# A change to a kernel

A Trainium2 kernel in Tile. Each change is traced through the code before it is run; then its result is given, and at the end why.

## The inputs

The reference program's inputs, by name, type and shape:

~~~text
x: float32 [4, 128, 96, 96]
L0_conv_in_proj_w: float32 [512, 32]
L0_conv_in_proj_b: float32 [512]
L0_conv_dw_w: float32 [256, 1, 5]
L0_conv_ssm_in_w: float32 [32, 256]
L0_conv_ssm_delta_w: float32 [32, 256]
L0_conv_ssm_delta_b: float32 [32]
L0_conv_ssm_b_w: float32 [32, 256]
L0_conv_ssm_b_b: float32 [32]
L0_conv_ssm_c_w: float32 [32, 256]
L0_conv_ssm_c_b: float32 [32]
L0_conv_ssm_d: float32 [32]
L0_conv_ssm_out_w: float32 [256, 32]
L0_conv_mix_w: float32 [256, 64]
L0_conv_mix_b: float32 [256]
L0_conv_out_proj_w: float32 [128, 256]
L0_conv_out_proj_b: float32 [128]
L0_conv_fuse_w: float32 [128, 512]
L0_conv_fuse_b: float32 [128]
~~~

## The kernel

This version passes the check below. Parts that the changes do not touch are left out, as marked.

~~~python
from contextlib import ExitStack
import concourse.bass as bass
import concourse.tile as tile
from concourse import mybir
from concourse._compat import with_exitstack
from concourse.masks import make_identity
F32 = mybir.dt.float32
I32 = mybir.dt.int32
AF = mybir.ActivationFunctionType
ALU = mybir.AluOpType
P = 128
B, DIM, HH, WW = 4, 128, 96, 96
L = HH * WW
HID, MH, K = 256, 32, 5
GN_GROUPS, GN_EPS = 32, 1e-5
DMIN, DMAX = 0.999, 0.9999
MID, HALF = 0.99945, 0.00044998
PAD = K // 2
R = 4
LN = 16
NS = HH // LN
N = LN * WW // R
M = WW // R
LAG = 6
UB = 8
NP = NS * R
# ... lines 27 to 36 left out
):
    nc = tc.nc
    wp = ctx.enter_context(tc.tile_pool(name="weights", bufs=1))
    big = ctx.enter_context(tc.tile_pool(name="big", bufs=1))
    sp = ctx.enter_context(tc.tile_pool(name="stats", bufs=2))
    ps = ctx.enter_context(tc.tile_pool(name="psum", bufs=1, space=bass.MemoryType.PSUM))
    dp = ctx.enter_context(tc.tile_pool(name="kept", bufs=1, space=bass.MemoryType.DRAM))
    acc = big.tile([P, HH, R, M], F32, name="acc")
    accf = acc.rearrange("p h r m -> p (h r m)")
    x_in = [big.tile([P, R, N + 1], F32, name=f"x_in{s}") for s in range(2)]
# ... lines 47 to 49 left out
        for order, dirs in (("V", ((0, 2), (1, 3))), ("H", ((2, 0), (3, 1))))
    ]
    units = []
    for ph, (b, order, dirs) in enumerate(phases):
        for st in range(NS):
# ... lines 55 to 70 left out
    NU = len(units)
    psum = ps.tile([P, 8, 512], F32, name="psum")
    SSM, TAPS, PROJ = 0, 0, (4, 5)
    FRONT = (7, 6, 2, 3)
    GATE = {True: (6, 4, 5, 7), False: (4, 7, 6, 5)}
    def plan(with_front):
        return (PROJ, FRONT[:2]) if with_front else (FRONT[:2], PROJ)
    def bank(i):
        return psum[:, i, :]
    def mm(o, col, lhsT, rhs, start, stop):
        r = slice(32 * col, 32 * col + 32)
        nc.tensor.matmul(o[r, : rhs.shape[-1]], lhsT, rhs, start=start, stop=stop,
                         skip_group_check=True)
    gmeans = wp.tile([P, 2, P], F32, name="gmean")
# ... lines 85 to 87 left out
    for base, step, mult in ((0, -per, 1), (per - 1, per, -1)):
# ... lines 89 to 97 left out
    for e in range(2):
        nc.gpsimd.tensor_copy(gmeans[:, 1, bass.ts(e, 64)], gmeans[:, 0, bass.ts(1 - e, 64)])
    gmask = wp.tile([P, 4], F32, name="gmask")
    nc.gpsimd.memset(gmask, 1.0)
    for base, step, mult in ((0, -MH, 1), (MH - 1, MH, -1)):
        nc.gpsimd.affine_select(
            out=gmask,
            in_=gmask,
# ... lines 106 to 111 left out
    SC = 384
    NSC = L // SC
    stats, free = {}, [FRONT[1]]
    def stats_of(b):
        if b not in stats:
            stats[b] = sp.tile([P, NSC, 6], F32, tag="bn", name=f"bn_{b}")
        return stats[b]
    def product(o, lhsT, rhs):
        for c in range(4):
            mm(o, c, lhsT[:, 32 * c : 32 * c + 32], rhs, True, True)
    def stats_finish(b):
        mv = sp.tile([P, 2], F32, tag="mv", name=f"mv_{b}")
        nc.vector.bn_aggr(mv, stats[b].rearrange("p c s -> p (c s)"))
        yield
        pm = bank(free[0])
        product(pm[:, 0:1], gmean, mv[:, 0:1])
        mean = sp.tile([P, 1], F32, tag="mean", name=f"mean_{b}")
        nc.vector.tensor_copy(mean, pm[:, 0:1])
        dev = sp.tile([P, 1], F32, tag="dev", name=f"dev_{b}")
        nc.vector.tensor_sub(dev, mv[:, 0:1], mean)
        ex = sp.tile([P, 1], F32, tag="ex", name=f"ex_{b}")
        nc.vector.scalar_tensor_tensor(ex, dev, dev, mv[:, 1:2], ALU.mult, ALU.add)
        gm4 = sp.tile([P, 4], F32, tag="gm4", name=f"gm4_{b}")
        nc.vector.tensor_scalar_mul(gm4, gmask, mean)
        yield
        pv = bank(free[0])
        for e in range(2):
            product(pv[:, e : e + 1], gmeans[:, e, :], ex)
        var = sp.tile([P, 2], F32, tag="var", name=f"var_{b}")
        nc.vector.tensor_scalar_add(var, pv[:, 0:2], GN_EPS)
        inv = sp.tile([P, 2], F32, tag="inv", name=f"inv_{b}")
        if b == b0:
            std = sp.tile([P, 2], F32, tag="err", name="std")
            nc.scalar.activation(std, var, AF.Sqrt)
            nc.scalar.activation(first_table, std[:, 0:1], AF.Silu)
            nc.vector.reciprocal(inv, std)
        else:
            bits = inv.bitcast(I32)
            nc.vector.tensor_single_scalar(bits, var.bitcast(I32), 1, ALU.logical_shift_right)
            nc.vector.tensor_scalar(bits, bits, -1.0, float(0x5F3759DF), ALU.mult, ALU.add)
            err = sp.tile([P, 2], F32, tag="err", name=f"err_{b}")
            for turn in range(3):
                if turn:
                    yield
                nc.gpsimd.tensor_mul(err, inv, inv)
                nc.gpsimd.tensor_mul(err, err, var)
                nc.gpsimd.tensor_scalar(err, err, -0.5, 1.5, ALU.mult, ALU.add)
                nc.gpsimd.tensor_mul(inv, inv, err)
        yield
        wns = sp.tile([P, 2, P], F32, tag="wn", name=f"wn_{b}")
        for e in range(2):
            nc.vector.tensor_scalar_mul(wns[:, e, :], w_in[:, e, :], inv[:, e : e + 1])
        wn = wns[:, 0, :]
        bn = sp.tile([P, 8], F32, tag="bnorm", name=f"bnorm_{b}")
        stats[b] = (wns, bn)
        yield
        pb = bank(free[0])
        product(pb[:, 0:4], wn, gm4)
        if b == b0:
            for g in range(4):
                for q in range(R):
                    mm(pb[:, 4 + g : 5 + g], q, wn[0:32, 32 * g : 32 * g + 32], mean[0:32, :], True, True)
            nc.vector.tensor_sub(bn, b_in, pb[:, 0:8])
        else:
            nc.vector.tensor_sub(bn[:, 0:4], b_in[:, 0:4], pb[:, 0:4])
            spread = sp.tile([P, 4], F32, tag="spread", name=f"spread_{b}")
            shift = sp.tile([P, 1], F32, tag="shift", name=f"shift_{b}")
            nc.vector.tensor_copy(shift, pb[:, 0:1])
            nc.vector.tensor_scalar_mul(spread, gmask, shift)
            yield
            pq = bank(free[0])
            for q in range(R):
                mm(pq[:, 0:4], q, id32, spread, True, True)
            nc.vector.tensor_sub(bn[:, 4:8], b_in[:, 4:8], pq[:, 0:4])
        nc.vector.tensor_scalar_mul(bn[:, 2:4], bn[:, 2:4], 0.5)
    def half(s):
        return slice(64 * s, 64 * s + 64)
    def fresh(step):
        return step * UB < NU and step % NS < NS // 2
    def load_front(step, s, r, q):
        if fresh(step):
            un = units[step * UB + s]
            nc.sync.dma_start(
                x_in[s][r, q, :], xs[un["b"], un["lay"], r, q, bass.ds(un["st"] * N, N + 1)]
            )
    def gate_at(un):
        return (un["p"] + PAD) % R, (un["p"] + PAD) // R
    def mirror(n):
        return None if n % NP < NP // 2 else NP - 1 - n % NP
    def load_gate(i):
        if i < NU and mirror(i // 2) is None:
            un = units[i]
            q, _ = gate_at(un)
            nc.sync.dma_start(
                x_in[un["s"]][half(1 - un["s"]), q, :],
                xs[un["b"], un["lay"], half(1 - un["s"]), q, bass.ds(un["st"] * N, N + 1)],
            )
    def load(src, name, queue=nc.sync):
        t = wp.tile(list(src.shape), F32, tag=name, name=name)
        queue.dma_start(t, src)
        return t
    def load_x(chunks):
        for c, n in chunks:
            nc.sync.dma_start(accf[:, bass.ds(c * SC, n * SC)], xr[b0, :, bass.ds(c * SC, n * SC)])
            for e in range(c, c + n):
                nc.vector.bn_stats(stats_of(b0)[:, e, :], accf[:, bass.ts(e, SC)])
    b0 = phases[0][0]
    mid = wp.tile([P, 1], F32, name="mid")
    nc.gpsimd.memset(mid, MID)
    first_table = wp.tile([P, 1], F32, name="first_table")
    nc.gpsimd.memset(first_table, 1.0)
    nc.scalar.activation(first_table, first_table, AF.Sqrt)
    w_small = load(small, "small", nc.scalar)
    load_x([(0, 1), (1, 1), (2, 1), (3, 2), (5, 2), (7, 3), (10, 4), (14, 4), (18, 4), (22, 2)])
    w_out_fuse = load(fuse, "fuse")
    w_main = load(main, "main")
    for s in range(2):
        load_front(0, s, half(s), slice(0, R))
    for i in range(UB):
        load_gate(i)
    w_dw = w_small[:, 0:64].rearrange("p (s g m) -> p s g m", s=2, g=4)
    b_in, w_tap, b_proj = w_small[:, 64:72], w_small[:, 72:77], w_small[:, 77:79]
    d_sb, b_mix, b_out, b_fuse = (w_small[:, a:b] for a, b in ((79, 80), (80, 82), (82, 83), (83, 84)))
    w_out = w_out_fuse[:, 0:HID]
    w_fuse = w_out_fuse[:, HID : HID + 4 * P].rearrange("p (d c) -> p d c", d=4)
    w_mix = w_out_fuse[:, HID + 4 * P :].rearrange("p (j c) -> p j c", j=2)
    w_in, w_proj = (
        w_main[:, bass.ts(e, HID)].rearrange("p (j c) -> p j c", j=2) for e in range(2)
    )
    w_so = w_main[:, bass.ts(2, HID)]
    def less_of(p):
        return 1 if p < 2 else 0
    def less_rows(s, p):
        low = 64 * ((less_of(p) + s + 1) % 2)
        return slice(low, low + 64)
    band = wp.tile([P, 2, R, 4, 32], F32, name="band")
    less = wp.tile([P, R, 4, 32], F32, name="less")
    w_fin = wp.tile([P, 4, 2, P], F32, name="w_fin")
    b_fin = wp.tile([P, 1], F32, name="b_fin")
    id32 = wp.tile([P, 32], F32, name="id32")
    ident = wp.tile([P, P], F32, name="ident")
    make_identity(nc, ident)
    for q in range(R):
        r = slice(32 * q, 32 * q + 32)
        nc.gpsimd.tensor_copy(id32[r, :], ident[r, r])
    for s in range(2):
        for p in range(R):
            for k in range(2):
                r, to = slice(0, P), band[:, s, p]
                if k == less_of(p):
                    r, to = less_rows(s, p), less[:, p]
                m = R * k - p + R - 1
                shape = [r.stop - r.start, 4, 32]
                nc.gpsimd.tensor_mul(
                    to[r],
                    id32[r].unsqueeze(1).broadcast_to(shape),
                    w_dw[r, s, :, m : m + 1].broadcast_to(shape),
# ... lines 269 to 273 left out
    wk = ctx.enter_context(tc.tile_pool(name="work", bufs=2))
    gates = [wk.tile([P, 2, 2, N], F32, tag=f"gate{e}", bufs=1, name=f"gate{e}") for e in range(2)]
    kept = [
        [dp.tile([P, 2, 2, N], F32, tag=f"kept{e}_{m}", name=f"kept{e}_{m}") for m in range(NP // 2 - 2)]
# ... lines 278 to 280 left out
    def chunks_of(t):
        un = units[2 * t]
        b, k = un["b"] + 1, t % R
        if un["order"] == "V" and b < B and k > 1:
            return [(b, un["st"] * R + 2 * (k - 2) + e) for e in range(2)]
        return []
    def load_chunks(t):
        for b, c in chunks_of(t):
            chunks[b, c] = wk.tile([P, SC], F32, tag="xs", bufs=4, name=f"xs_{b}_{c}")
            nc.sync.dma_start(chunks[b, c], xr[b, :, bass.ts(c, SC)])
    def stats_chunks(t):
        for b, c in chunks_of(t):
            nc.vector.bn_stats(stats_of(b)[:, c, :], chunks.pop((b, c)))
    sils = {}
    kept_sil = [
        [
            [
                dp.tile([P, 2, 2, N + 1], F32, tag=f"sil{e}_{st}_{g}", name=f"sil{e}_{st}_{g}")
# ... lines 299 to 303 left out
    ]
    def front(i, banks):
        for _ in front_parts(i, banks):
            pass
    def front_parts(i, banks, half=False):
        step, g = divmod(i, R)
        if step * UB >= NU:
            return
        st = step % NS
# ... lines 313 to 317 left out
        elif g == 0 and fresh(step):
            sils[step] = wk.tile([P, 2, 2, 4, N + 1], F32, tag="sil", name=f"sil_{step}")
# ... lines 320 to 324 left out
        after_front(step, g)
    def edges(step, g, j, engine):
        sil = sils[step]
        if j == 0:
            for s in range(2):
                engine.memset(sil[64 * s : 64 * s + 64, s, 0, g, 0:1], 0.0)
        elif g < 2:
            engine.memset(sil[:, :, 1, g, 0:1], 0.0)
    def after_front(step, g):
        for s in range(2):
            load_front(step + 1, s, slice(64 * s + 32, 64 * s + 64), slice(g, g + 1))
        if g == R - 1:
            for s in range(2):
                load_front(step + 1, s, slice(64 * s, 64 * s + 32), slice(0, R))
        if step % NS < NS // 2 - 1:
            to_keep.append((step, g))
        if step > 1:
            keep_silu(1)
    to_keep = []
    def keep_silu(n):
        for step, g in to_keep[:n]:
            nc.sync.dma_start(kept_sil[step // NS % 2][step % NS][g], sils[step][:, :, :, g, :])
        del to_keep[:n]
    def load_silu(step, gs):
        if 0 in gs:
            sils[step] = wk.tile([P, 2, 2, 4, N + 1], F32, tag="sil", name=f"sil_{step}")
        for g in gs:
            nc.sync.dma_start(
                sils[step][:, :, :, g, :], kept_sil[step // NS % 2][NS - 1 - step % NS][g]
            )
    def in_proj(step, g, s, j, bk):
        wn = stats[units[step * UB]["b"]][0]
        r = slice(64 * s + 32 * j, 64 * s + 32 * j + 32)
        for c in range(4):
            m, q = (c, g) if j else (g, R - 1 - c if s else c)
            mm(bank(bk), c, wn[r, s, 32 * m : 32 * m + 32], x_in[s][r, q, :], True, True)
    def silu(step, g, s, j, bk):
        bn = stats[units[step * UB]["b"]][1]
        nc.scalar.activation(
            sils[step][:, s, j, g, :],
            bank(bk)[:, : N + 1],
            AF.Silu,
            bias=bn[:, 1:2] if j else bn[:, 4 + g : 5 + g],
        )
    def compute_front(step, g, banks, half=False):
        parts = [(s, j) for s in range(2) for j in range(2)]
        for s, j in parts:
            in_proj(step, g, s, j, banks[2 * s + j])
        yield
        for s, j in parts:
            silu(step, g, s, j, banks[2 * s + j])
            if half and (s, j) == (0, 1):
                yield
    def gate(bi, s, j, to):
        un = units[bi]
        q, off = gate_at(un)
        r = slice(64 * (1 - s) + 32 * j, 64 * (1 - s) + 32 * j + 32)
        nc.tensor.matmul(bank(to)[:, :N], stats[un["b"]][0][r, s, :], x_in[s][r, q, off : off + N],
                         start=True, stop=True)
    turning = (6, 0, 2)
    def ssm(bi, s):
        k = bi - NU + 8 + s
        return turning[k % 3] if bi >= NU - 8 else SSM + 2 * s
    def out_of(bi, s, j):
        z = tbs[bi]
        r = slice(64 * j + 32 * s, 64 * j + 32 * s + 32)
        nc.tensor.matmul(bank(ssm(bi, s) + j)[:, :N], w_so[r, bass.ts(j, P)], z[r, :],
                         start=bi not in seeded, stop=True, skip_group_check=True)
    seeded = set()
    def under(bi, s):
        seeded.add(bi)
        nc.scalar.copy(psum[:, ssm(bi, s) : ssm(bi, s) + 2, :N], us[bi][:, s])
    def sigmoids(bi, to):
        bn = stats[units[bi]["b"]][1]
        n = bi // 2
        gv = gates[n % 2]
        for s in range(2):
            for j in (1, 0) if s and to == GATE[False] else (0, 1):
                nc.scalar.activation(
                    gv[:, s, j, :],
                    bank(to[2 * s + j])[:, :N],
                    AF.Tanh,
                    bias=bn[:, 2 + j : 3 + j],
                    scale=0.5,
                )
            load_gate(bi + s + UB)
        if n % NP < NP // 2 - 2:
            nc.sync.dma_start(kept[n // NP % 2][n % NP], gv)
    old_gates = {}
    def load_kept(n):
        m = mirror(n)
        if n < NU // 2 - R and m is not None and m < NP // 2 - 2:
            old_gates[n] = gates[m % 2]
            nc.sync.dma_start(old_gates[n], kept[n // NP % 2][m])
    def load_last(t):
        n = NU // 2 - R
        if t == n:
            lasts.append(wk.tile([P, 2, 2, 4, N + 1], F32, tag="sil", name="last_gates"))
        for e in ((0, 1), (), (2,), (3,))[t - n]:
            old_gates[n + e] = lasts[0][:, :, :, e, :N]
            nc.sync.dma_start(old_gates[n + e], kept[n // NP % 2][mirror(n + e)])
    lasts = []
    def gates_and_out(bi, with_front):
        to = GATE[with_front] if bi else (4, 5, 7, 6)
        if bi == 0:
            for s in range(2):
                for j in range(2):
                    out_of(bi, s, j)
            for s in range(2):
                for j in range(2):
                    gate(bi, s, j, to[2 * s + j])
            sigmoids(bi, to)
            return
        gate(bi, 0, 0, to[0])
        gate(bi, 0, 1, to[1])
        if with_front:
            gate(bi, 1, 0, to[2])
            out_of(bi, 1, 0)
            out_of(bi, 0, 0)
            out_of(bi, 0, 1)
            out_of(bi, 1, 1)
            gate(bi, 1, 1, to[3])
        else:
            out_of(bi, 1, 0)
            gate(bi, 1, 0, to[2])
            out_of(bi, 1, 1)
            out_of(bi, 0, 1)
            out_of(bi, 0, 0)
            gate(bi, 1, 1, to[3])
        sigmoids(bi, to)
    def gating(bi, s):
        v = units[bi + s]["v"] = us[bi][:, s]
        m = mirror(bi // 2)
        if m is None:
            g = gates[bi // 2 % 2][:, s]
        else:
            g = old_gates.get(bi // 2, gates[m % 2])[:, 1 - s, :, ::-1]
        pz = psum[:, ssm(bi, s) : ssm(bi, s) + 2, :N]
        if bi == 0 and s == 0:
            for e in range(2):
                pe = psum[:, SSM + 2 * e : SSM + 2 * e + 2, :N]
                nc.vector.tensor_add(pe, pe, us[bi][:, e])
        elif bi and bi not in seeded:
            nc.vector.tensor_add(pz, pz, v)
        nc.vector.scalar_tensor_tensor(v, g, 1.0, pz, ALU.add, ALU.mult)
    us = {}
    def columns(step, sil, k):
        if fresh(step):
            return sil[..., k : k + N]
        return sil[..., 1 - k : 1 - k + N][..., ::-1]
    def blocks(step):
        return [sils[step][:, s if fresh(step) else 1 - s, 0] for s in range(2)]
    def conv(i, banks):
        step, p = units[i]["step"], units[i]["p"]
        sil, k, b0 = blocks(step), less_of(p), min(banks)
        for s in range(2):
            for g in range(4):
                mm(bank(b0 + s), g, band[:, s, p, g, :], columns(step, sil[s][:, g, :], 1 - k),
                   True, False)
    def conv_less(i, banks):
        step, p = units[i]["step"], units[i]["p"]
        sil, k, b0 = blocks(step), less_of(p), min(banks)
        for g in range(4):
            for s in range(2):
                r = less_rows(s, p)
                mm(bank(b0 + s), g, less[r, p, g, :], columns(step, sil[s][r, g, :], k),
                   False, True)
        if banks == PROJ:
            for s in range(2):
                nc.scalar.copy(us[i][:, s, 0, :], bank(b0 + s)[:, :N])
        else:
            nc.scalar.copy(us[i][:, :, 0, :], psum[:, b0 : b0 + 2, :N])
    def new_u(i):
        us[i] = wk.tile([P, 2, 2, N], F32, tag="u", bufs=LAG + 2, name=f"u_{units[i]['id']}")
    def taps(i, ks, first=None):
        un = units[i]
        step = un["step"]
        sil = sils[step][:, :, 1] if fresh(step) else sils[step][:, ::-1, 1, ::-1]
        part = psum[:, TAPS : TAPS + 2, :N]
        for k in ks:
            off, q = divmod(un["p"] + k, R)
            src = columns(step, sil[:, :, q, :], off)
            if k == 0 and first:
                first.tensor_scalar_mul(part, src, w_tap[:, 0:1])
            elif k == 0:
                nc.scalar.activation(part, src, AF.Copy, scale=w_tap[:, 0:1])
            else:
                nc.vector.scalar_tensor_tensor(
                    us[i][:, :, 1, :] if k == K - 1 else part,
                    src,
                    w_tap[:, k : k + 1],
                    part,
                    ALU.mult,
                    ALU.add,
                )
    scans, tbs, tms = {}, {}, {}
    qb, qc, qa, qs = (slice(MH * i, MH * (i + 1)) for i in range(4))
    def proj(i, banks, apart=False):
        step, p = units[i]["step"], units[i]["p"]
        if step not in scans:
            t0 = wk.tile([P, N, R], F32, tag="t0", name=f"t0_{step}")
            scans[step] = t0.rearrange("p n r -> p r n")
        ta = scans[step]
        tb = tbs[i] = wk.tile([P, N], F32, tag="t1", bufs=LAG + 1, name=f"t1_{units[i]['id']}")
        turns = [(e, j) for j in ((1, 0) if i else (0, 1)) for e in range(2)]
        apart = apart or not i
        for e, j in sorted(turns) if apart and i else turns:
            if i == 0 and (e, j) == (0, 0):
                first = front_parts(R, (5, 4, 2, 3), half=True)
                next(first)
                next(first)
                first_tap(2)
                for _ in first:
                    pass
            for c, cols in enumerate(((qb, qb, qa, qa), (qs, qs, qc, qc))[e]):
                first, end = (j == 0, j == 1) if apart else (j == 1, j == 0)
                mm(bank(banks[e]), c, w_proj[:, j, cols], us[i][:, c % 2, j, :], first, end)
        pa, pb = (bank(bk)[:, :N] for bk in banks)
        tm = tms[i] = wk.tile([P, N], F32, tag="tm", name=f"tm_{units[i]['id']}")
        nc.scalar.activation(tm, pa, AF.Tanh, bias=b_proj[:, 0:1])
        nc.scalar.copy(tb[0:64, :], pb[0:64, :])
        if i == NU - 2:
            nc.scalar.activation(
                ta[64:P, p, :], tm[64:P, :], AF.Identity, bias=mid[64:P, :], scale=HALF
            )
        nc.scalar.activation(tb[64:P, :], pb[64:P, :], AF.Tanh, bias=b_proj[64:P, 1:2])
        if i < NU - 2:
            nc.gpsimd.tensor_scalar(*decay(i))
        nc.gpsimd.tensor_mul(ta[0:64, p, :], tb[0:64, :], tm[0:64, :])
    def decay(i):
        a = scans[units[i]["step"]][64:P, units[i]["p"], :]
        return (a, tms[i][64:P, :], HALF, MID, ALU.mult, ALU.add)
    def scale_s(i):
        s = tbs[i][0:64, :]
        nc.scalar.activation(s, s, AF.Copy, scale=d_sb[0:64, 0:1])
    def first_tap(i):
        if i < NU:
            taps(i, range(1))
    def scan(step, part):
# ... lines 564 to 574 left out
        )
    def outputs(i, copy=nc.gpsimd.tensor_copy, engine=nc.gpsimd, r=slice(0, N)):
        ta, tb, p = scans[units[i]["step"]], tbs[i], units[i]["p"]
        engine.tensor_mul(ta[0:64, p, r], tb[64:P, r], ta[64:P, p, r])
        engine.tensor_add(tb[0:64, r], ta[0:64, p, r], tb[0:64, r])
        if copy:
            copy(tb[64:P, :], tb[0:64, :])
    done, reload = [], []
    def send():
        for b, r in done:
            nc.sync.dma_start(out[b, :, r], accf[:, r])
            if b + 1 < B:
                reload.append((b + 1, r))
        done.clear()
    def accumulate(bu, bk, adder=nc.gpsimd, last=False):
        b, s, p, st = bu["b"], bu["s"], bu["p"], bu["st"]
        py = bank(bk)
        direct = last and (s == 1 or bu["order"] == "H")
        for j in range(2):
            for c in range(4):
                mm(py, c, w_fin[:, bu["dir"], j, 32 * c : 32 * c + 32], bu["v"][:, j, :],
                   j == 0, j == 1)
        y = py[:, :N]
        if not direct:
            ys = wk.tile([P, N], F32, tag="ys", bufs=4, name=f"ys_{bu['id']}")
            if s == 0 and bu["order"] == "H":
                nc.scalar.activation(ys, y, AF.Identity, bias=b_fin)
            else:
                nc.scalar.copy(ys, y)
            y = ys
        if s == 1:
            y, p, st = y[:, ::-1], R - 1 - p, NS - 1 - st
        if bu["order"] == "V":
            part = acc.rearrange("p (m q) r c -> p m q r c", q=R)[
                :, :, p, :, bass.ds(st * LN // R, LN // R)
            ]
            y = y.rearrange("p (c r m) -> p m r c", r=R, m=M)
        else:
            part = acc[:, bass.ts(st, LN), p, :]
            y = y.rearrange("p (h m) -> p h m", m=M)
        def add():
            if direct and s == 0:
                adder.scalar_tensor_tensor(part, y, b_fin, part, ALU.add, ALU.add)
            else:
                adder.tensor_add(part, y, part)
            if bu["order"] == "H" and bu["st"] >= NS // 2 and bu["p"] == R - 1:
                done.extend((b, bass.ts(2 * st + e, LN * WW // 2)) for e in range(2))
        return add
    later, soon = [], []
    waiting, held = [], []
    def recurrence(t):
        i, k = 2 * t, t % R
        if k < 2 and 0 <= t // R - 1 < NU // UB:
            scan(t // R - 1, k)
        if 0 <= i - 10 < NU:
            outputs(i - 10)
    def head_banks(t):
        return PROJ if t % 2 or t >= LAG else FRONT[1::-1]
    def pair(t):
        i, k, bi = 2 * t, t % R, 2 * (t - LAG)
        back = bi >= 0
        old = back and mirror(bi // 2) is not None
        late = bi > 2 and (bi - 2) % (NU // B) == 0
# ... lines 638 to 641 left out
        banks, w = plan(with_front or not back)
# ... lines 643 to 674 left out
        un = units[i]
        stats_chunks(t)
        ending = old and t % (2 * NP) > NP + NP // 2
        def stats_piece(at_end=False):
            if later and k > 1 and at_end == ending and t % (2 * NP) not in (27, 39):
                next(later[0], None)
# ... lines 681 to 686 left out
        for add in held:
            add()
        held.clear()
        if waiting:
            add = accumulate(waiting.pop(0), w[0], *final)
            if late:
                held.append(add)
# ... lines 694 to 700 left out
        if ahead:
            accumulate(waiting.pop(0), w[1], *final)()
            free[0] = w[0]
            stats_piece()
# ... lines 705 to 721 left out
        if back:
            if k == 2 and t + 1 < NU // 2:
                soon.append(bi // 2 + 2)
            else:
                load_kept(bi // 2 + 2)
            if waiting:
                add = accumulate(waiting.pop(0), w[1])
                if late:
                    held.append(add)
                else:
                    add()
            first_tap(i + 2)
        if t == NU // 2 - 1:
            for s in range(2):
                under(bi + 2, s)
        if t == NU // 2 - 1:
            outputs(i - 8, None)
        if ending:
            free[0] = FRONT[0]
            stats_piece(True)
        proj(i, PROJ if back else banks, between)
        if not old and t > 0:
            scale_s(i - 2)
        if back:
            waiting.extend(units[bi : bi + 2])
        if t >= NU // 2 - 4:
            load_last(t)
        if bi > 0 and bi % (NU // B) == 0:
            send()
    def tail():
        first, end = NU // 2 - LAG, NU // 2
        wait = []
        def ssm_out(n):
            for s in range(2):
                for j in range(2):
                    out_of(2 * n, s, j)
        def z_copy(n):
            nc.scalar.copy(tbs[2 * n][64:P, :], tbs[2 * n][0:64, :])
        def gate_units(n):
            for s in range(2):
                gating(2 * n, s)
                under(2 * n + 2, s)
        def product(n, s, bk):
            if s == 0:
                accumulate(units[2 * n], bk)()
            else:
                wait.append(accumulate(units[2 * n + 1], bk, nc.vector, True))
        def add():
            wait.pop(0)()
            send()
        z_copy(first + 1)
        ssm_out(first)
        gate_units(first)
        adds = [accumulate(waiting.pop(0), bk) for bk in (4, 5)]
        scale_s(NU - 2)
        for part in range(2):
            scan(NU // UB - 1, part)
            outputs(2 * first + 4, None, r=bass.ts(part, N // 2))
        ssm_out(first + 1)
        outputs(2 * first + 8, None)
# ... lines 782 to 799 left out
        last = 2 * (end - 1)
        half = N // 2
        for s in range(2):
# ... lines 803 to 805 left out
            for e in range(2):
                r = bass.ts(e, half)
                pz = psum[:, ssm(last, s) : ssm(last, s) + 2, r]
                nc.vector.scalar_tensor_tensor(v[:, :, r], g[:, :, r], 1.0, pz, ALU.add, ALU.mult)
        spots = iter((5, 4, 2, 3, 7, 6))
        for i, s, e in ((-2, 1, 0), (-1, 0, 0), (-1, 0, 1), (-2, 1, 1), (-1, 1, 0), (-1, 1, 1)):
            i += NU // 2
            bu = units[2 * i + s]
            r = bass.ts(e, half)
            py = bank(next(spots))
            for j in range(2):
                for c in range(4):
                    mm(py, c, w_fin[:, bu["dir"], j, 32 * c : 32 * c + 32], us[2 * i][:, s, j, r],
                       j == 0, j == 1)
            y = py[:, :half]
            lines = bu["st"] * LN + e * LN // 2
            if s:
                lines = HH - lines - LN // 2
                y = y[:, ::-1]
            part = acc[:, bass.ds(lines, LN // 2), R - 1 - bu["p"] if s else bu["p"], :]
            y = y.rearrange("p (h m) -> p h m", m=M)
            if s:
                nc.vector.tensor_add(part, y, part)
            else:
                nc.vector.scalar_tensor_tensor(part, y, b_fin, part, ALU.add, ALU.add)
            if bu["p"] == R - 1:
                region = bass.ds(lines * WW, LN // 2 * WW)
                nc.sync.dma_start(out[bu["b"], :, region], accf[:, region])
    def start():
        w_of = wp.tile([P, 4, 2, P], F32, name="w_of")
        def filler(n):
            nc.tensor.matmul(
                bank(7)[:, :n], accf[:, bass.ds(10 * SC, P)], accf[:, bass.ds(10 * SC, n)],
                start=True, stop=True,
            )
        def outer(d, i, copy):
            for j in range(2):
                nc.tensor.matmul(
                    bank(i)[:, bass.ts(j, P)], w_out[:, bass.ts(j, P)], w_fuse[:, d, :],
                    start=True, stop=True,
                )
            copy(w_of[:, d].rearrange("p j c -> p (j c)"), bank(i)[:, : 2 * P])
        def inner(ds, i):
            for n, (d, j) in enumerate((d, j) for d in ds for j in range(2)):
                nc.tensor.matmul(
                    bank(i)[:, bass.ts(n, P)], w_mix[:, j, :], w_of[:, d, j, :],
                    start=True, stop=True,
                )
            to = w_fin[:, ds[0] : ds[-1] + 1].rearrange("p d j c -> p (d j c)")
            nc.vector.tensor_scalar_mul(to, bank(i), 0.5)
        pieces = stats_finish(b0)
        for n in (512, 512, 512):
            filler(n)
        next(pieces)
        for n in (512, 512):
            filler(n)
        next(pieces)
        outer(0, 0, nc.scalar.copy)
        outer(1, 1, nc.scalar.copy)
        next(pieces)
        outer(2, 4, nc.scalar.copy)
# ... lines 867 to 871 left out
        sils[0] = wk.tile([P, 2, 2, 4, N + 1], F32, tag="sil", name="sil_0")
        banks = ((2, 3), (6, 7), (0, 1), (4, 5)), ((2, 3), (6, 7), (4, 5), (2, 3))
        def burst(j, g):
            for s in range(2):
                in_proj(0, g, s, j, banks[j][g][s])
        def silus(j, g):
            for s in range(2):
                silu(0, g, s, j, banks[j][g][s])
            edges(0, g, j, nc.vector)
        def load_rows(j, r):
            for s in range(2):
                load_front(1, s, slice(64 * s + 32 * j, 64 * s + 32 * j + 32), r)
# ... lines 884 to 895 left out
        load_rows(0, slice(0, R))
        load_rows(1, slice(0, 1))
        silus(0, 3)
        new_u(0)
        burst(1, 2)
        silus(1, 0)
        taps(0, (0,), nc.vector)
        burst(1, 3)
        load_rows(1, slice(1, R))
        silus(1, 1)
        taps(0, (1,))
        conv(0, head_banks(0))
        silus(1, 2)
        taps(0, (2,))
        silus(1, 3)
        conv_less(0, head_banks(0))
        taps(0, (3, 4))
        to_keep.extend((0, g) for g in range(R))
        keep_silu(R)
        pf = bank(3)
        terms = [(w_of[:, 0, j, :], b_mix[:, j : j + 1]) for j in range(2)] + [(w_fuse[:, 0, :], b_out)]
        for i, (lhsT, rhs) in enumerate(terms):
            nc.tensor.matmul(pf[:, 0:1], lhsT, rhs, start=(i == 0), stop=(i == len(terms) - 1))
        nc.scalar.activation(b_fin, pf[:, 0:1], AF.Identity, bias=b_fuse)
    with tc.manual_schedule(
        engines={
            nc.tensor.engine, nc.vector.engine, nc.scalar.engine, nc.gpsimd.engine, nc.sync.engine
        }
    ):
        start()
        for t in range(NU // 2):
            pair(t)
        tail()
_NAMES = ["xr", "xs", "small", "fuse", "main"]
def kernel(**inputs):
    import numpy as np
    import concourse.bacc as bacc
    from concourse.bass_utils import run_bass_kernel_spmd
    v = {k.removeprefix("L0_conv_"): np.asarray(a) for k, a in inputs.items()}
    x = v["x"]
    def halves(wT):
        return wT.reshape(2, P, -1).transpose(1, 0, 2)
    seq_h = x.reshape(B, DIM, L)
    seq_v = x.transpose(0, 1, 3, 2).reshape(B, DIM, L)
    seqs = np.stack([seq_v, seq_v[:, :, ::-1], seq_h, seq_h[:, :, ::-1]], axis=1)
    seqs[:, 1::2] = np.roll(seqs[:, 1::2], 64, axis=2)
    seqs = np.pad(seqs, ((0, 0), (0, 0), (0, 0), (PAD, PAD)))
    dw = np.pad(v["dw_w"].reshape(HID, K)[:P].reshape(4, 32, K), ((0, 0), (0, 0), (R - 1, R)))
    bb, cb, db = v["ssm_b_b"], v["ssm_c_b"], v["ssm_delta_b"]
    mix = np.zeros((P, 2, P), np.float32)
    for g in range(4):
        r = slice((g % 2) * 64, (g % 2) * 64 + 64)
        mix[r, g // 2, r] = v["mix_w"][g * 64 : (g + 1) * 64, :]
    w_in = v["in_proj_w"].reshape(4, P, 32).transpose(0, 2, 1).reshape(P, P)
    small = [
# ... lines 951 to 954 left out
        np.tile(v["in_proj_b"][:P].reshape(4, 32).T, (R, 1)),
        v["dw_w"].reshape(HID, K)[P:],
        np.concatenate([bb, bb, db, db]),
        np.concatenate([cb, cb, cb, cb]),
        np.tile(v["ssm_d"], 4),
# ... lines 960 to 963 left out
    fuse = [v["out_proj_w"], v["fuse_w"].reshape(DIM, 4, DIM).transpose(2, 1, 0), mix]
    main = [
# ... lines 966 to 972 left out
        np.tile(v["ssm_out_w"].T, (4, 1)),
# ... lines 974 to 984 left out
    for name in _NAMES:
        a = np.ascontiguousarray(laid[name])
        arrays[f"in_{name}"] = a
        args.append(
            nc.dram_tensor(
# ... lines 990 to 992 left out
    res = nc.dram_tensor("out_0", (B, DIM, L), F32, kind="ExternalOutput").ap()
# ... lines 994 to 999 left out
~~~

## The check

Each version is built for the chip and then run in the instruction-level simulator with its race detector on. The run must end, and the outputs must be finite and agree with the reference within bounds. A version can fail by a data race, a semaphore race, a deadlock, NaN or inf, wrong values, a read of memory that it has not written, or a refusal by the build. The simulator fills memory that was never written with NaN and refuses most reads of bytes that still belong to an earlier tile. Tile gives a tile its slot at its first write; tiles of one tag take their slots in the order in which the code first writes them, while other ready work may be reordered; a deadlock over slots is found when the kernel is built.

## Change 1, to the kernel above

~~~diff
--- before.py
+++ after.py
@@ -120,6 +120,8 @@
         for c in range(4):
             mm(o, c, lhsT[:, 32 * c : 32 * c + 32], rhs, True, True)
     def stats_finish(b):
+        if b != b0:
+            yield
         mv = sp.tile([P, 2], F32, tag="mv", name=f"mv_{b}")
         nc.vector.bn_aggr(mv, stats[b].rearrange("p c s -> p (c s)"))
         yield
@@ -127,6 +129,8 @@
         product(pm[:, 0:1], gmean, mv[:, 0:1])
         mean = sp.tile([P, 1], F32, tag="mean", name=f"mean_{b}")
         nc.vector.tensor_copy(mean, pm[:, 0:1])
+        if b != b0:
+            yield
         dev = sp.tile([P, 1], F32, tag="dev", name=f"dev_{b}")
         nc.vector.tensor_sub(dev, mv[:, 0:1], mean)
         ex = sp.tile([P, 1], F32, tag="ex", name=f"ex_{b}")
@@ -139,6 +143,8 @@
             product(pv[:, e : e + 1], gmeans[:, e, :], ex)
         var = sp.tile([P, 2], F32, tag="var", name=f"var_{b}")
         nc.vector.tensor_scalar_add(var, pv[:, 0:2], GN_EPS)
+        if b != b0:
+            yield
         inv = sp.tile([P, 2], F32, tag="inv", name=f"inv_{b}")
         if b == b0:
             std = sp.tile([P, 2], F32, tag="err", name="std")
@@ -153,11 +159,14 @@
             for turn in range(3):
                 if turn:
                     yield
+                    yield
                 nc.gpsimd.tensor_mul(err, inv, inv)
                 nc.gpsimd.tensor_mul(err, err, var)
                 nc.gpsimd.tensor_scalar(err, err, -0.5, 1.5, ALU.mult, ALU.add)
                 nc.gpsimd.tensor_mul(inv, inv, err)
         yield
+        if b != b0:
+            yield
         wns = sp.tile([P, 2, P], F32, tag="wn", name=f"wn_{b}")
         for e in range(2):
             nc.vector.tensor_scalar_mul(wns[:, e, :], w_in[:, e, :], inv[:, e : e + 1])
@@ -177,12 +186,14 @@
             spread = sp.tile([P, 4], F32, tag="spread", name=f"spread_{b}")
             shift = sp.tile([P, 1], F32, tag="shift", name=f"shift_{b}")
             nc.vector.tensor_copy(shift, pb[:, 0:1])
+            yield
             nc.vector.tensor_scalar_mul(spread, gmask, shift)
             yield
             pq = bank(free[0])
             for q in range(R):
                 mm(pq[:, 0:4], q, id32, spread, True, True)
             nc.vector.tensor_sub(bn[:, 4:8], b_in[:, 4:8], pq[:, 0:4])
+            yield
         nc.vector.tensor_scalar_mul(bn[:, 2:4], bn[:, 2:4], 0.5)
     def half(s):
         return slice(64 * s, 64 * s + 64)
@@ -215,6 +226,9 @@
             nc.sync.dma_start(accf[:, bass.ds(c * SC, n * SC)], xr[b0, :, bass.ds(c * SC, n * SC)])
             for e in range(c, c + n):
                 nc.vector.bn_stats(stats_of(b0)[:, e, :], accf[:, bass.ts(e, SC)])
+    rp = ctx.enter_context(tc.tile_pool(name="shared", bufs=1))
+    def shared():
+        return rp.tile([P, 16 * P], F32, tag="shared", name="shared")
     b0 = phases[0][0]
     mid = wp.tile([P, 1], F32, name="mid")
     nc.gpsimd.memset(mid, MID)
@@ -223,7 +237,8 @@
     nc.scalar.activation(first_table, first_table, AF.Sqrt)
     w_small = load(small, "small", nc.scalar)
     load_x([(0, 1), (1, 1), (2, 1), (3, 2), (5, 2), (7, 3), (10, 4), (14, 4), (18, 4), (22, 2)])
-    w_out_fuse = load(fuse, "fuse")
+    w_out_fuse = shared()
+    nc.sync.dma_start(w_out_fuse[:, 0 : 2 * HID + 4 * P], fuse)
     w_main = load(main, "main")
     for s in range(2):
         load_front(0, s, half(s), slice(0, R))
@@ -234,7 +249,8 @@
     d_sb, b_mix, b_out, b_fuse = (w_small[:, a:b] for a, b in ((79, 80), (80, 82), (82, 83), (83, 84)))
     w_out = w_out_fuse[:, 0:HID]
     w_fuse = w_out_fuse[:, HID : HID + 4 * P].rearrange("p (d c) -> p d c", d=4)
-    w_mix = w_out_fuse[:, HID + 4 * P :].rearrange("p (j c) -> p j c", j=2)
+    w_mix = w_out_fuse[:, HID + 4 * P : 2 * HID + 4 * P].rearrange("p (j c) -> p j c", j=2)
+    w_of = w_out_fuse[:, 2 * HID + 4 * P :].rearrange("p (d j c) -> p d j c", d=4, j=2)
     w_in, w_proj = (
         w_main[:, bass.ts(e, HID)].rearrange("p (j c) -> p j c", j=2) for e in range(2)
     )
@@ -353,16 +369,26 @@
                 sils[step][:, :, :, g, :], kept_sil[step // NS % 2][NS - 1 - step % NS][g]
             )
     def in_proj(step, g, s, j, bk):
+        for c in range(4):
+            in_proj_tile(step, g, s, j, bk, c)
+    def in_proj_tile(step, g, s, j, bk, c):
         wn = stats[units[step * UB]["b"]][0]
         r = slice(64 * s + 32 * j, 64 * s + 32 * j + 32)
-        for c in range(4):
-            m, q = (c, g) if j else (g, R - 1 - c if s else c)
-            mm(bank(bk), c, wn[r, s, 32 * m : 32 * m + 32], x_in[s][r, q, :], True, True)
+        m, q = (c, g) if j else (g, R - 1 - c if s else c)
+        mm(bank(bk), c, wn[r, s, 32 * m : 32 * m + 32], x_in[s][r, q, :], True, True)
     def silu(step, g, s, j, bk):
         bn = stats[units[step * UB]["b"]][1]
         nc.scalar.activation(
             sils[step][:, s, j, g, :],
             bank(bk)[:, : N + 1],
+            AF.Silu,
+            bias=bn[:, 1:2] if j else bn[:, 4 + g : 5 + g],
+        )
+    def silu_both(step, g, j, b0):
+        bn = stats[units[step * UB]["b"]][1]
+        nc.scalar.activation(
+            sils[step][:, :, j, g, :],
+            psum[:, b0 : b0 + 2, : N + 1],
             AF.Silu,
             bias=bn[:, 1:2] if j else bn[:, 4 + g : 5 + g],
         )
@@ -381,6 +407,12 @@
         r = slice(64 * (1 - s) + 32 * j, 64 * (1 - s) + 32 * j + 32)
         nc.tensor.matmul(bank(to)[:, :N], stats[un["b"]][0][r, s, :], x_in[s][r, q, off : off + N],
                          start=True, stop=True)
+    def gate_tile(n, s, j, to, c):
+        un = units[2 * n + s]
+        q, off = gate_at(un)
+        r = slice(64 * (1 - s) + 32 * j, 64 * (1 - s) + 32 * j + 32)
+        mm(bank(to), c, stats[un["b"]][0][r, s, bass.ts(c, 32)], x_in[s][r, q, off : off + N],
+           True, True)
     turning = (6, 0, 2)
     def ssm(bi, s):
         k = bi - NU + 8 + s
@@ -390,10 +422,27 @@
         r = slice(64 * j + 32 * s, 64 * j + 32 * s + 32)
         nc.tensor.matmul(bank(ssm(bi, s) + j)[:, :N], w_so[r, bass.ts(j, P)], z[r, :],
                          start=bi not in seeded, stop=True, skip_group_check=True)
+    def out_tile(bi, s, j, c):
+        r = slice(64 * j + 32 * s, 64 * j + 32 * s + 32)
+        mm(bank(ssm(bi, s) + j), c, w_so[r, bass.ds(j * P + 32 * c, 32)], tbs[bi][r, :], False, True)
     seeded = set()
     def under(bi, s):
         seeded.add(bi)
         nc.scalar.copy(psum[:, ssm(bi, s) : ssm(bi, s) + 2, :N], us[bi][:, s])
+    def tanh_one(n, to, s, j, bk):
+        bn = stats[units[2 * n]["b"]][1]
+        nc.scalar.activation(
+            to[:, s, j, :], bank(bk)[:, :N], AF.Tanh, bias=bn[:, 2 + j : 3 + j], scale=0.5
+        )
+    def tanh_both(n, to, j, b0):
+        bn = stats[units[2 * n]["b"]][1]
+        nc.scalar.activation(
+            to[:, :, j, :],
+            psum[:, b0 : b0 + 2, :N],
+            AF.Tanh,
+            bias=bn[:, 2 + j : 3 + j],
+            scale=0.5,
+        )
     def sigmoids(bi, to):
         bn = stats[units[bi]["b"]][1]
         n = bi // 2
@@ -411,11 +460,15 @@
         if n % NP < NP // 2 - 2:
             nc.sync.dma_start(kept[n // NP % 2][n % NP], gv)
     old_gates = {}
+    def tile_of(n):
+        m = mirror(n)
+        return gates[((n % NP if m is None else m) + n // NP) % 2]
     def load_kept(n):
         m = mirror(n)
+        if n % NP < 3 and NP <= n < NU // 2:
+            nc.sync.dma_start(tile_of(n), kept[n // NP % 2][n % NP])
         if n < NU // 2 - R and m is not None and m < NP // 2 - 2:
-            old_gates[n] = gates[m % 2]
-            nc.sync.dma_start(old_gates[n], kept[n // NP % 2][m])
+            nc.sync.dma_start(tile_of(n), kept[n // NP % 2][m])
     def load_last(t):
         n = NU // 2 - R
         if t == n:
@@ -456,9 +509,9 @@
         v = units[bi + s]["v"] = us[bi][:, s]
         m = mirror(bi // 2)
         if m is None:
-            g = gates[bi // 2 % 2][:, s]
+            g = tile_of(bi // 2)[:, s]
         else:
-            g = old_gates.get(bi // 2, gates[m % 2])[:, 1 - s, :, ::-1]
+            g = old_gates.get(bi // 2, tile_of(bi // 2))[:, 1 - s, :, ::-1]
         pz = psum[:, ssm(bi, s) : ssm(bi, s) + 2, :N]
         if bi == 0 and s == 0:
             for e in range(2):
@@ -494,6 +547,14 @@
                 nc.scalar.copy(us[i][:, s, 0, :], bank(b0 + s)[:, :N])
         else:
             nc.scalar.copy(us[i][:, :, 0, :], psum[:, b0 : b0 + 2, :N])
+    def less_both(i, banks):
+        step, p = units[i]["step"], units[i]["p"]
+        sil, k = blocks(step), less_of(p)
+        for g in range(4):
+            for s in range(2):
+                r = less_rows(s, p)
+                mm(bank(banks[s]), g, less[r, p, g, :], columns(step, sil[s][r, g, :], k), False, True)
+        nc.scalar.copy(us[i][:, :, 0, :], psum[:, banks[0] : banks[0] + 2, :N])
     def new_u(i):
         us[i] = wk.tile([P, 2, 2, N], F32, tag="u", bufs=LAG + 2, name=f"u_{units[i]['id']}")
     def taps(i, ks, first=None):
@@ -748,6 +809,121 @@
             load_last(t)
         if bi > 0 and bi % (NU // B) == 0:
             send()
+    def pair_of_tiles(t):
+        i, k, n, end = 2 * t, t % R, t - LAG, NU // 2
+        bi, last = 2 * n, t == end - 1
+        cb, db = ((6, 7), (4, 5))[:: 1 if t % 2 == 0 else -1]
+        late = (n - 1) % (NP * 2) == 0
+        step, g = divmod(t + R, R)
+        fronted, gated = fresh(step), None
+        if mirror(n + 1) is None and (n + 1) % NP > 2:
+            gated = n + 1
+            to = tile_of(gated)
+        elif t % NP in (17, 18, 19) and t + LAG + 1 < end:
+            gated = t + LAG + 1
+            to = shared()[:, : 4 * N].rearrange("p (s j n) -> p s j n", s=2, j=2)
+        if not fronted:
+            front(t + R, None)
+        for e in soon:
+            load_kept(e)
+        soon.clear()
+        if t < end - 2:
+            send()
+        if len(reload) == 4 and (k == 1 or late):
+            for b, r in reload:
+                nc.sync.dma_start(accf[:, r], xr[b, :, r])
+            reload.clear()
+        if t == LAG + 2:
+            for j in (1, 0):
+                b0 = cb[0] if j else SSM + 2
+                for c in range(4):
+                    for s in range(2):
+                        gate_tile(n, s, j, b0 + s, c)
+                tanh_both(n, tile_of(n), j, b0)
+            for s in range(2):
+                load_gate(bi + s + UB)
+        new_u(i)
+        taps(i, (1, 2))
+        piece = later and k > 1
+        if piece:
+            free[0] = SSM + 2
+            next(later[0], None)
+        taps(i, (3, 4))
+        if piece:
+            next(later[0], None)
+        conv(i, cb)
+        under(bi, 1)
+        if t > LAG + 2:
+            scale_s(i - 4)
+        less_both(i, cb)
+        recurrence(t)
+        stats_chunks(t)
+        under(bi, 0)
+        for add in held:
+            add()
+        held.clear()
+        adds = [accumulate(waiting.pop(0), b, *((nc.vector, True) if last else ())) for b in db]
+        if late:
+            held.extend(adds)
+        else:
+            for add in adds:
+                add()
+        if fronted and g == 0:
+            sils[step] = wk.tile([P, 2, 2, 4, N + 1], F32, tag="sil", name=f"sil_{step}")
+        for j in (1, 0):
+            for c in range(4):
+                for s in range(2):
+                    if fronted:
+                        in_proj_tile(step, g, s, j, (db, cb)[j][s], c)
+                    elif gated is not None:
+                        gate_tile(gated, s, j, (db, cb)[j][s], c)
+                for e in range(2):
+                    out_tile(bi, 1 - j, e, c)
+        if fronted:
+            for s in range(2):
+                silu(step, g, s, 1, cb[s])
+        elif gated is not None:
+            for s in range(2):
+                tanh_one(gated, to, s, 1, cb[s])
+        gating(bi, 0)
+        first_tap(i + 2)
+        gating(bi, 1)
+        if fronted:
+            silu_both(step, g, 0, db[0])
+            if step % NS == 0:
+                for j in range(2):
+                    edges(step, g, j, nc.gpsimd)
+            after_front(step, g)
+        elif gated is not None:
+            tanh_both(gated, to, 0, db[0])
+            if gated % NP < NP // 2 - 2:
+                nc.sync.dma_start(kept[gated // NP % 2][gated % NP], to)
+            for s in range(2):
+                load_gate(2 * gated + s + UB)
+        if t % NP in (14, 15, 16, 17):
+            for s in range(2):
+                load_gate(2 * (t + 10) + s)
+        un = units[i]
+        if un["order"] == "V" and un["b"] + 1 < B and un["st"] == NS - 1 and k == R - 1:
+            later[:] = [stats_finish(un["b"] + 1)]
+        if t + 2 < end:
+            load_chunks(t + 2)
+        if k == 2 and not last:
+            soon.append(n + 2)
+        else:
+            load_kept(n + 2)
+        if last:
+            for s in range(2):
+                under(bi + 2, s)
+            outputs(i - 8, None)
+        proj(i, cb, True)
+        if last:
+            scale_s(i - 2)
+        waiting.extend(units[bi : bi + 2])
+        if t >= end - 4:
+            load_last(t)
+        if n % (NP * 2) == 0:
+            send()
     def tail():
         first, end = NU // 2 - LAG, NU // 2
         wait = []
@@ -832,7 +1008,6 @@
                 region = bass.ds(lines * WW, LN // 2 * WW)
                 nc.sync.dma_start(out[bu["b"], :, region], accf[:, region])
     def start():
-        w_of = wp.tile([P, 4, 2, P], F32, name="w_of")
         def filler(n):
             nc.tensor.matmul(
                 bank(7)[:, :n], accf[:, bass.ds(10 * SC, P)], accf[:, bass.ds(10 * SC, n)],
@@ -923,8 +1098,10 @@
         }
     ):
         start()
-        for t in range(NU // 2):
+        for t in range(LAG + 2):
             pair(t)
+        for t in range(LAG + 2, NU // 2):
+            pair_of_tiles(t)
         tail()
 _NAMES = ["xr", "xs", "small", "fuse", "main"]
 def kernel(**inputs):
~~~

### Trace

1. Hunks, in order.
 - `stats_finish`: extra `yield`s when `b != b0`; the bank is still `free[0]`.
 - `rp` pool, tag "shared", one slot of `[P, 2048]` F32; it holds `fuse` in columns 0:1024 and `w_of` in 1024:2048.
 - `in_proj_tile`, `silu_both`, `gate_tile`, `out_tile`, `tanh_one`, `tanh_both`, `less_both`: helpers over PSUM banks, `sils`, gates.
 - `tile_of`, `load_kept`, `gating`: which of `gates[0]`, `gates[1]` holds pair n, and which `kept` tile is reloaded.
 - `pair_of_tiles`: new body for t from 8 to 191; `pair` runs only for t = 0 to 7.
 - `start` loses its own `w_of`.

2. Constants. NS = 6, N = 384, NP = 24, NU = 384 (8 phases of 48 units), so there are 192 pairs. `fresh` holds for steps 0, 1, 2 of each six; `mirror(n)` is None for n % 24 < 12. In a pair, n = t - 6.

3. Shared tile. `2 * HID + 4 * P` = 1024, so `w_mix` is 768:1024 and `w_of` 1024:2048: disjoint and in range. The old two tiles held 4 KiB each; the new one holds 8 KiB, so there is no growth. Later `shared()` tiles need 4 * 384 = 1536 columns. The printed readers of the fuse views all stand in `start`, before the first reuse at t = 17. Tile waits for those readers before it gives the slot. Closed, apart from the left-out lines of `start`.

4. The `stats_finish` count. For b not b0 there are fifteen yields, hence sixteen `next` calls, two per pair with k > 1. `later` is set at t = 23 (V, last step, k = 3). The calls fall at t = 26, 27, 30, 31, 34, 35, 38, 39 and end at 39. The first use of the next batch's `stats[b]` is the gate of pair 48 at t = 41. It is in time.

5. Gate inputs. Slot q = (p + 2) % 4 is reused every four pairs. Gate 8 (q = 2) is computed at t = 13 and `load_gate(2 * (t + 10) + s)` at t = 14 loads pair 24 (q = 2). Likewise pairs 25, 26, 27 at t = 15, 16, 17, each after gates 9, 10, 11. At t = 17 `gated` = 24, loaded at 14. The inputs are in order.

6. Gate tiles. `tile_of(24)` is `gates[(0 + 1) % 2]` = `gates[1]`. Pair 22 (m = 1) uses `gates[1]`, and `load_kept(24)` follows its `gating` at t = 28. Pair 25 takes `gates[0]` after pair 23 (m = 0), and pair 26 takes `gates[1]` after 24. Gate 27 is written into `gates[0]` at t = 32, after pair 25. Slot selection closes.

7. Who writes each `kept` tile before it is read? The writers are
 - `sigmoids`: `if n % NP < NP // 2 - 2: nc.sync.dma_start(kept[n // NP % 2][n % NP], gv)`;
 - `pair_of_tiles`: `nc.sync.dma_start(kept[gated // NP % 2][gated % NP], to)`, only inside `elif gated is not None`.
 First phase: pairs 0 and 1 run in `pair(6)` and `pair(7)`, where `sigmoids(bi, to)` saves gates 0 and 1 into `kept[0][0]` and `kept[0][1]` (the call site in `pair` is left out, but `gates_and_out` computes the gate of its own `bi`, with `out_of(bi, ...)`). At t = 8, n = 2 and `gated = n + 1` = 3, so the saving line stores `kept[0][3]`. Then 4 at t = 9, up to 9 at t = 14.

8. Is gate 2 saved? Its only printed producer is the block `if t == LAG + 2:`. This ends in `tanh_both(n, tile_of(n), j, b0)` and two `load_gate(bi + s + UB)` calls. No `dma_start` to `kept` stands there. In the original, `sigmoids(4, to)` in `pair(8)` stored it; `pair(8)` no longer runs. So `kept[0][2]` is unwritten in the first phase. Its first writer is `gated` = 50, computed at t = 43 (43 % 24 = 19).

9. Is `kept[0][2]` read before that? `mirror(21)` = 23 - 21 = 2. At t = 25, n = 19, k = 1, the else branch calls `load_kept(21)`. The test `n < NU // 2 - R and m is not None and m < NP // 2 - 2` gives 21 < 188 and 2 < 10, so `nc.sync.dma_start(tile_of(n), kept[n // NP % 2][m])` reads `kept[0][2]`. That is eighteen pairs before its first write. `gating(42, s)` at t = 27 would then use these bytes for outputs. In the second phase `kept[1][2]` is stored by `gated` = 26 at t = 19, so only the first phase lacks it. The finding is certain on every schedule: the source has no earlier write at all.

10. PSUM accumulation in the new body. `under` places u in banks 0 to 3 and `out_tile` uses `start=False`. The Trainium skill's PSUM page says a matmul without first_mm adds only where the written bit is set, and that a first_mm matmul clears the bits of the whole 2 KiB bank in the quadrants written. At t = 8 the gate products for j = 0 write 384 columns of banks 2 and 3 with start set, so their bits are set there. In later pairs the previous `out_tile` leaves all 384 columns set. With `piece`, `free[0] = SSM + 2` = bank 2. At t = 27 `product(pm[:, 0:1], gmean, mv[:, 0:1])` starts a group on one column in all four quadrants, clearing the bits of columns 1 to 383. Then `under(bi, 1)` writes u by ScalarE, which sets no bits, and `out_tile(bi, 1, 0, c)` overwrites in bank 2. `gating` skips its `tensor_add` because `bi` is in `seeded`, so u is lost there. That is a second fault, of wrong values, met at t = 27, after the read at t = 25.

11. Other banks. At even t, cb = (6, 7) and db = (4, 5), swapped at odd t. `taps` uses banks 0 and 1 before `under(bi, 0)`; `first_tap(i + 2)` comes after `gating(bi, 0)` has read them. `conv` closes with `less_both` on the same `cb`. `silu_both` and `tanh_both` read two adjacent banks with one PSUM input, and write SBUF. Nothing else surfaces.

12. Weighing. The first fault met is the load of `kept[0][2]` at t = 25: a DRAM tile read before anything has written it, whatever the schedule. The lost u at t = 27 comes later and shows only in final values. Should the read be let through, NaN would follow from the same bytes, but the unwritten read is the cause and comes first. The forecast is a read of memory that was never written.

Verdict before the run: it reads memory that it has not written, or goes out of bounds (chance of passing: 3 in 100).

### Result

The version produced NaN or inf.

~~~text
NonfiniteError: kept0_2_181 has 196608 nan elements, 100%
~~~

## Trying a fix

Steps 7 to 9 found it: `kept0_2_181` is `kept[0][2]`, whose gate 2 the `t == LAG + 2` block never stores before `load_kept(21)`; every element is NaN. The missing store goes there. Step 10's bank-2 clearing by `free[0] = SSM + 2` is cured too, through idle `cb[0]`.

~~~diff
--- before.py
+++ after.py
@@ -841,4 +841,5 @@
                         gate_tile(n, s, j, b0 + s, c)
                 tanh_both(n, tile_of(n), j, b0)
+            nc.sync.dma_start(kept[n // NP % 2][n % NP], tile_of(n))
             for s in range(2):
                 load_gate(bi + s + UB)
@@ -847,5 +848,5 @@
         piece = later and k > 1
         if piece:
-            free[0] = SSM + 2
+            free[0] = cb[0]
             next(later[0], None)
         taps(i, (3, 4))
~~~

Gate 2 is stored after both tanh writes and before gate 4 reuses `gates[0]` at t = 9, so mirror pair 21 finds it. Statistics now use `cb[0]` before `conv(i, cb)` restarts every quadrant there, leaving the written bits of banks 2 and 3 alone. Each product is read before its yield. No tile or space is added. The remaining risk is an unseen fault in the left-out lines or the tail. Chance of passing: 77 in 100.

The patched version passed the check.

The run confirms both hunks together; the patched version was not run on a chip. The store supplies the missing gate, which cures the fault. By the code, moving `free[0]` to `cb[0]` removes step 10's bit clearing. It moves the waits: the statistics products follow the previous pair's reads of that bank, and `conv(i, cb)` follows their reads.

## Why change 1 failed

The deciding rule comes from the check's text: memory never written holds NaN. Before the change, `sigmoids(bi, to)` both computed gate 2 and saved it. A chip would be harmed too (not run): by the code, `gating(42, s)` would multiply by whatever bytes lie in that DRAM tile.

The trace in hindsight. The forecast named the right cause but the wrong kind: step 12 and the verdict expected the refusal of an unwritten read, while the check reported NaN in the unwritten tile itself; step 12 had NaN only as a fallback. Steps 8 and 9 decided the cause.

Step 7 leaned on the left-out call in `pair` for gates 0 and 1, and step 5 on the left-out fields of `units`. The message, naming index 2, agrees with step 7.

No run shown bears on step 10's second fault by itself. The failing run reported NaN and nothing on a lost u, and the patched version no longer uses bank 2 for the statistics. The argument rests on the PSUM page's rule, and whether the check would have reported that loss is open.

To carry over. When a loop body is replaced and its work shifts one iteration ahead, list each kept tile by index and find its writer before its first reader, the pair at the seam between the bodies above all. A special case that computes a value at the seam must also do the old body's save.
